# A change to a kernel

A Trainium2 kernel in raw Bass. Each change is traced through the code before it is run; then its result is given, and at the end why.

## The inputs

The reference program's inputs, by name, type and shape:

~~~text
L0_attn_x: float32 [16, 512, 128]
L0_attn_Wq: float32 [128, 128]
L0_attn_Wk: float32 [128, 128]
L0_attn_Wv: float32 [128, 128]
L0_attn_Wo: float32 [128, 128]
L0_attn_W_down_kv: float32 [128, 32]
L0_attn_W_up_k: float32 [32, 128]
L0_attn_W_up_v: float32 [32, 128]
L0_ffn_wq: float32 [128, 128]
L0_ffn_wk: float32 [128, 128]
L0_ffn_wv: float32 [128, 128]
L0_ffn_wo: float32 [128, 128]
L0_ffn_w_router: float32 [128, 8]
L0_ffn_wg: float32 [8, 128, 384]
L0_ffn_wu: float32 [8, 128, 384]
L0_ffn_wd: float32 [8, 384, 128]
L0_ffn_g1: float32 [128]
L0_ffn_g2: float32 [128]
~~~

## The kernel

This version passes the check below. Parts that the changes do not touch are left out, as marked.

~~~python
from contextlib import ExitStack
import numpy as np
import concourse.bass as bass
# ... lines 4 to 9 stand in the diff
P = 128
BATCH, SEQ, D = 16, 512, 128
HEADS, HD = 16, 8
QT = SEQ // P
LATENT = 32
# ... lines 15 to 24 stand in the diff
TERMS = 6
# ... lines 26 to 29 left out
Q_UP, K_DOWN, Q_DOWN, K_UP = range(4)
STACKS = {DECAYED: [Q_UP, Q_DOWN, K_DOWN, K_UP], CAUSAL: [Q_UP, K_DOWN]}
SPLIT_AT = {DECAYED: [(1, 2), (1, 5), (1, 8), (1, 11)], CAUSAL: [(1, 5), (2, 2)]}
NEAR_LOADS = 3
# ... lines 34 to 49 stand in the diff
    eng.wait_ge(sem, value)
def wait_apart(eng, passed, sem, value):
# ... lines 52 to 70 stand in the diff
    return (b, g - 2, par, ka) if ka else None
def flushed(b, g, par, ka, kp):
# ... lines 73 to 75 left out
def scored(b, g, par, ka, kp):
# ... lines 77 to 91 stand in the diff
        scaled = sb("scaled", [P, 4, SEQ])
        parts = sb("parts", [P, 4, 3, SEQ], BF16)
        values = [sb(f"values{i}", [P, QT, HEADS, HD + 1]) for i in range(2)]
        decay = sb("decay", [P, 2 * SEQ - P])
        grow = sb("grow", [P, SEQ])
        shrink = sb("shrink", [P, SEQ])
        causal = sb("causal", [P, SEQ])
        ident = sb("ident", [P, P])
# ... lines 100 to 103 left out
        x_in = sb("x_in", [P, QT, D])
        xn = sb("xn", [P, QT, D])
        xr = sb("xr", [P, QT, D])
        x_t = sb("x_t", [P, SEQ])
# ... lines 108 to 111 left out
        o_t = x_t
        junk = sb("junk", [P, 2, SEQ], BF16)
        bn = sb("bn", [P, QT, 6])
# ... lines 115 to 117 left out
        rstd = sb("rstd", [P, QT])
        rms = sb("rms", [P, QT])
        small = sb("small", [P, 4, QT])
# ... lines 121 to 128 left out
        wq = {DECAYED: sb("wq_a", [P, D]), CAUSAL: sb("wq_f", [P, D])}
        wk = {DECAYED: sb("wk_a", [P, D]), CAUSAL: sb("wk_f", [P, D])}
        wv = {DECAYED: sb("wv_a", [P, D]), CAUSAL: sb("wv_f", [P, D])}
# ... lines 132 to 137 stand in the diff
        score_b = [pb(f"score_b{i}", [P, 2 * SEQ]) for i in range(2)]
        heads_sum = pb("heads_sum", [P, SEQ])
        bank = pb("bank", [P, SEQ])
        bank_bf = bank[:, :].bitcast(BF16)
        sp_passed, dve_passed, pool_passed = sem("sp_passed"), sem("dve_passed"), sem("pool_passed")
        consts_loaded = sem("consts_loaded")
        wkv_loaded = sem("wkv_loaded")
        dve_setup = sem("dve_setup")
# ... lines 146 to 151 stand in the diff
        bn_done = sem("bn_done")
        moments_ready = sem("moments_ready")
        chain_done = sem("chain_done")
        xn_ready = sem("xn_ready")
        xr_ready = sem("xr_ready")
        xt_made, xt_taken = sem("xt_made"), sem("xt_taken")
        q_made, q_taken = sem("q_made"), sem("q_taken")
        k_made, k_taken = sem("k_made"), sem("k_taken")
        qrot_made, qrot_taken = sem("qrot_made"), sem("qrot_taken")
        krot_made, krot_taken = sem("krot_made"), sem("krot_taken")
        v_made, v_taken = sem("v_made"), sem("v_taken")
# ... lines 163 to 169 left out
        ln_stored = sem("ln_stored")
# ... lines 171 to 179 left out
        y_made, y_taken = sem("y_made"), sem("y_taken")
# ... lines 181 to 183 left out
        y_normed = sem("y_normed")
        residual_loaded = sem("residual_loaded")
        y_ready = sem("y_ready")
        y_stored = sem("y_stored")
        block = ctx.enter_context(nc.Block())
# ... lines 189 to 195 stand in the diff
        down = y[:, 0, 0:LATENT]
        wkv, wkv_t = y[:, 1, :], y[:, 2, :]
        down_t = y[0:LATENT, 3, :]
        @block.sync
        def _(sp):
# ... lines 201 to 246 left out
            def body(b, par, ka, kp, kn):
                p, q = b + 1, b - 1
# ... lines 249 to 260 stand in the diff
                    load_max_rows(scored(b, 0, par, ka, kp))
                if ka == DECAYED:
# ... lines 263 to 269 stand in the diff
                if ka == DECAYED:
                    load_far(b, 2, par)
                if kp:
                    if kn:
# ... lines 274 to 281 stand in the diff
                    for i in range(len(STACKS[kn])):
# ... lines 283 to 289 left out
                if ka:
                    load_max_rows(scored(b, 3, par, ka, kp))
                if kn == DECAYED:
# ... lines 293 to 302 stand in the diff
            pe.wait_ge(consts_loaded, 16 * len(CONSTS))
            pe.wait_ge(dve_setup, 3)
            nc.tensor.transpose(bank[:, 0:P], wkv, ident[:, :]).then_inc(fold_made, 1)
# ... lines 306 to 308 left out
            nc.tensor.matmul(bank[:, 0:P], down_t, up_k, start=True, stop=True).then_inc(fold_made, 1)
            pe.wait_ge(fold_taken, 3)
            nc.tensor.matmul(bank[:, 0:P], down_t, up_v, start=True, stop=True).then_inc(fold_made, 1)
# ... lines 312 to 317 stand in the diff
                wait(pe, a_maxed, n - 1)
# ... lines 319 to 366 left out
            def body(b, par, ka, kp, kn):
                p, q = b + 1, b - 1
                free = [(ot_taken, 4 * b - 3) if kp else (v_taken, b + 1) if ka else (fold_taken, 4)]
                def take_bank(taken, value):
                    wait(pe, *free[0])
                    free[0] = (taken, value)
                for g in range(GROUPS):
                    now, before = finishing(b, g, par, ka, kp), flushed(b, g, par, ka, kp)
                    maxed = scored(b, g, par, ka, kp)
                    for u in range(UNITS):
# ... lines 377 to 393 left out
                        if (g, u) == (0, 12) and kn:
                            take_bank(xt_taken, p + 1)
# ... lines 396 to 402 stand in the diff
                            last.then_inc(xt_made, 1)
                        if (g, u) == (0, 15) and kn:
                            take_bank(q_taken, p + 1)
                            pe.wait_ge(xt_taken, p + 1)
# ... lines 407 to 413 stand in the diff
                            take_bank(k_taken, p + 1)
# ... lines 415 to 421 stand in the diff
                            take_bank(v_taken, p + 1)
# ... lines 423 to 451 left out
        def _(act):
# ... lines 453 to 456 left out
            def body(b, par, ka, kp, kn):
                p, q = b + 1, b - 1
                for g in range(GROUPS):
                    now, before = finishing(b, g, par, ka, kp), flushed(b, g, par, ka, kp)
                    maxed = scored(b, g, par, ka, kp)
                    for u in range(UNITS):
# ... lines 463 to 476 left out
                        if u == 6 and before:
# ... lines 478 to 480 left out
                            nc.scalar.activation(heads_t[:, :], heads_sum[:, :], ACT.Copy).then_inc(pv_taken, 1)
                        if u == 5 and maxed:
                            mb, mg, _, kind = maxed
# ... lines 484 to 490 stand in the diff
                        if (g, u) == (0, 13) and kn:
                            act.wait_ge(xt_made, p + 1)
                            wait(act, v_made, p)
# ... lines 494 to 511 left out
                        if (g, u) == (2, 13) and kn:
                            act.wait_ge(v_made, p + 1)
                            wait(act, pv_done, 16 * b)
                            act.wait_ge(dve_setup, 8)
                            nc.scalar.activation(values[1 - par][:, :, :, 0:HD],
                                                 bank[:, :].rearrange("p (t h d) -> p t h d", t=QT, h=HEADS),
# ... lines 518 to 524 stand in the diff
        def _(dve):
            def link(n, ins):
                ins.then_inc(dve_setup, 1)
                dve.wait_ge(dve_setup, n)
# ... lines 529 to 532 left out
            link(3, nc.vector.tensor_tensor(wkv, wk_in, wv_in, ALU.add))
# ... lines 534 to 540 stand in the diff
                w3 = w[:, :].rearrange("p (h d) -> p h d", d=HD)
                nc.vector.tensor_scalar(rot[:, :, 0:half], w3[:, :, half:HD], -1.0, None, ALU.mult)
                last = nc.vector.tensor_copy(rot[:, :, half:HD], w3[:, :, 0:half])
            link(6, last)
# ... lines 545 to 557 stand in the diff
                            dve.wait_ge(k_made, p + 1)
# ... lines 559 to 562 left out
                            dve.wait_ge(scaled_ready, 4 * (p + 1))
# ... lines 564 to 570 stand in the diff
                              .then_inc(y_taken, 1)
# ... lines 572 to 595 left out
                        if (g, u) == (0, 7) and kn:
# ... lines 597 to 604 stand in the diff
                            last.then_inc(xn_ready, 1)
# ... lines 606 to 633 left out
                        if (g, u) == (1, 13) and kn == CAUSAL:
                            dve.wait_ge(k_made, p + 1)
# ... lines 636 to 642 stand in the diff
                            for i, (sg, su) in enumerate(SPLIT_AT[kn]):
                                if (g, u) == (sg, su + 1):
                                    dve.wait_ge(part0_ready, tensors_before(p, kn) + i + 1)
# ... lines 646 to 667 left out
        def _(pool):
# ... lines 669 to 705 left out
            def body(b, par, ka, kp, kn):
                p, q = b + 1, b - 1
                for g in range(GROUPS):
# ... lines 709 to 712 left out
                    for u in range(UNITS):
# ... lines 714 to 737 left out
                        if (g, u) == (0, 7) and kn == CAUSAL:
                            wait_apart(pool, pool_passed, chain_done, prep_chain(p, kn) + 6)
                            wait_apart(pool, pool_passed, xn_ready, p + 1)
                            wait_apart(pool, pool_passed, xt_made, p)
                            nc.gpsimd.tensor_tensor(xr[:, :, :], xn[:, :, :],
# ... lines 743 to 753 stand in the diff
                            for i, (sg, su) in enumerate(SPLIT_AT[kn]):
                                if (g, u) == (sg, su + 3):
                                    wait_apart(pool, pool_passed, part1_ready, tensors_before(p, kn) + i + 1)
# ... lines 757 to 771 left out
def experts_program(nc, t):
    ctx = ExitStack()
    with ctx:
        def sb(name, shape, dt=F32):
            return ctx.enter_context(nc.sbuf_tensor(name, shape, dt))
        def pb(name, shape, dt=F32):
            return ctx.enter_context(nc.psum_tensor(name, shape, dt))
        def sem(name):
            return ctx.enter_context(nc.semaphore(name))
        w_gate = sb("w_gate", [P, EXPERTS, HIDDEN])
        w_up = sb("w_up", [P, EXPERTS, HIDDEN])
        w_down = sb("w_down", [P, EXPERTS, HC, D])
# ... lines 784 to 786 left out
        lower = sb("lower", [P, EXPERTS, EXPERTS])
        half = sb("half", [P, QT])
# ... lines 789 to 791 left out
        x1 = [sb(f"x1_{i}", [P, QT, D]) for i in range(2)]
# ... lines 793 to 796 left out
        bn = sb("h_bn", [P, QT, 6])
        mom = sb("h_moments", [P, QT, 2])
# ... lines 799 to 804 left out
        top = sb("top", [P, QT])
# ... lines 806 to 810 left out
        total = sb("total", [P, QT])
        gate_ps = [pb(f"gate_ps{i}", [P, SEQ]) for i in range(2)]
        up_ps = [pb(f"up_ps{i}", [P, SEQ]) for i in range(2)]
        down_ps = [pb(f"down_ps{i}", [P, QT, D]) for i in range(2)]
# ... lines 815 to 821 stand in the diff
        rms_chain = sem("rms_chain")
# ... lines 823 to 838 left out
        block = ctx.enter_context(nc.Block())
# ... lines 840 to 842 left out
            return tensor[n].rearrange("(t p) d -> p t d", p=P)
# ... lines 844 to 852 stand in the diff
            sp.dma_start(eye[:, :], t["ident"]).then_inc(weights_loaded, 16)
            sp.dma_start(g2[:, :], t["g2"].rearrange("(d a) -> d a", a=1)).then_inc(weights_loaded, 16)
            sp.dma_start(router[:, :], t["w_router"]).then_inc(weights_loaded, 16)
            sp.dma_start(lower[:, :, :], t["lower"]).then_inc(weights_loaded, 16)
            sp.dma_start(h_in[0][:, :, :], rows(t["h"], 0)).then_inc(h_loaded, 16)
            sp.dma_start(w_gate[:, :, :], t["wg"].rearrange("x d h -> d x h")).then_inc(weights_loaded, 16)
            sp.dma_start(w_up[:, :, :], t["wu"].rearrange("x d h -> d x h")).then_inc(weights_loaded, 16)
            sp.dma_start(w_down[:, :, :, :], t["wd"].rearrange("x (c p) d -> p x c d", p=P))\
              .then_inc(weights_loaded, 16)
            def body(n, par, more):
                real = not (isinstance(n, int) and n < 0)
                if real:
                    wait_apart(sp, sp_passed, out_ready, n - 1)
                    wait_apart(sp, sp_passed, x1_loaded, 16 * n)
                    sp.dma_start(x1[par][:, :, :], rows(t["x1"], n)).then_inc(x1_loaded, 16)
                if more and real:
                    wait_apart(sp, sp_passed, down_taken, EXPERTS * n)
                    wait_apart(sp, sp_passed, h_loaded, 16 * (n + 1))
                    sp.dma_start(h_in[1 - par][:, :, :], rows(t["h"], n + 1)).then_inc(h_loaded, 16)
                if real:
                    wait_apart(sp, sp_passed, out_ready, n + 1)
                    sp.dma_start(rows(t["out"], n), acc[par][:, :, :]).then_inc(out_stored, 16)
            run_groups(sp, body)
            wait_apart(sp, sp_passed, out_stored, 16 * BATCH)
# ... lines 877 to 922 left out
        def _(act):
            act.wait_ge(weights_loaded, 16 * NW)
            def body(n, par, more):
                real = not (isinstance(n, int) and n < 0)
                for x in range(EXPERTS):
                    if x == 2 and more:
                        act.wait_ge(ht_made, n + 2)
                        wait(act, down_made, EXPERTS * n)
                        nc.scalar.activation(h_t[1 - par][:, :], turn_ps[:, :], ACT.Copy, scale=g2[:, 0:1])\
                          .then_inc(ht_taken, 1)
                    if x == 5 and more:
                        act.wait_ge(route_a, 2 * (n + 2))
                        wait(act, route_b, ROUTE * (n + 1))
                        nc.scalar.activation(e[:, :, :], e_in[:, :, :], ACT.Exp).then_inc(e_ready, 1)
                    if not real:
                        continue
                    for c in range(HC):
                        k = HC * (EXPERTS * n + x) + c
                        act.wait_ge(gate_made, k + 1)
                        wait(act, hidden_made, k - 1)
                        nc.scalar.activation(gated[(HC * x + c) % 2][:, :], gate_ps[(HC * x + c) % 2][:, :], ACT.Silu)\
                          .then_inc(gate_taken, 1)
            run_groups(act, body)
# ... lines 946 to 1038 left out
        def _(pool):
            nc.gpsimd.memset(half[:, :], -0.5).then_inc(half_ready, 1)
            wait_apart(pool, pool_passed, half_ready, 1)
            def body(n, par, more):
# ... lines 1043 to 1058 left out
                if real:
# ... lines 1060 to 1062 left out
                    nc.gpsimd.tensor_tensor(rstd2[:, :], small2[:, :], half[:, :], ALU.pow).then_inc(out_chain, 1)
                    wait_apart(pool, pool_passed, out_normed, n + 1)
                    wait_apart(pool, pool_passed, x1_loaded, 16 * (n + 1))
# ... lines 1066 to 1077 stand in the diff
          "L0_ffn_w_router": "w_router", "L0_ffn_wg": "wg", "L0_ffn_wu": "wu", "L0_ffn_wd": "wd",
          "L0_ffn_g1": "g1", "L0_ffn_g2": "g2"}
def tables():
    i = np.arange(SEQ, dtype=np.float64)
    off = np.arange(P)[:, None] - (np.arange(2 * SEQ - P)[None, :] - (SEQ - P))
# ... lines 1083 to 1087 left out
    causal = np.zeros((P, SEQ), np.float32)
    causal[:, SEQ - P:] = np.where(rows[None, :] > rows[:, None], NEG, 0.0)
    n = np.arange(EXPERTS)
    made = {
# ... lines 1092 to 1098 stand in the diff
    import concourse.bacc as bacc
# ... lines 1100 to 1110 left out
~~~

## The check

Each version is built for the chip and then run in the instruction-level simulator with its race detector on. The run must end, and the outputs must be finite and agree with the reference within bounds. A version can fail by a data race, a semaphore race, a deadlock, NaN or inf, wrong values, a read of memory that it has not written, or a refusal by the build. The simulator fills memory that was never written with NaN and refuses most reads of bytes that still belong to an earlier tile.

## Change 1, to the kernel above

~~~diff
--- before.py
+++ after.py
@@ -4,6 +4,7 @@
 from concourse import mybir
 F32 = mybir.dt.float32
 BF16 = mybir.dt.bfloat16
+I32 = mybir.dt.int32
 ALU = mybir.AluOpType
 ACT = mybir.ActivationFunctionType
 AX = mybir.AxisListType
@@ -15,10 +16,11 @@
 EXPERTS, HIDDEN = 8, 384
 HC = HIDDEN // P
 DECAY = 0.01 * 0.01
+CLAMP = 10000.0
+SCALE = float(1.0 / (np.sqrt(np.float32(D)) + 1e-8))
 LN_EPS, RMS_EPS = 1e-5, 1e-6
 NEG = -3.0e38
 DECAYED, CAUSAL = 1, 2
-NB = 2 * BATCH
 HEADS_PER_GROUP = 4
 GROUPS = HEADS // HEADS_PER_GROUP
 UNITS = HEADS_PER_GROUP * QT
@@ -34,16 +36,6 @@
 FAR_LOADS = 2
 MAX_LOADS = {DECAYED: 6, CAUSAL: 3}
 PREP_CHAIN = {DECAYED: 2, CAUSAL: 6}
-def tensors_before(p, kind):
-    return 4 * p if kind == DECAYED else 4 * BATCH + 2 * (p - BATCH)
-def max_loads(b, g, kind):
-    s = GROUPS * b + g
-    if kind == DECAYED:
-        return 16 * MAX_LOADS[DECAYED] * (s + 1)
-    n = GROUPS * BATCH
-    return 16 * (MAX_LOADS[DECAYED] * n + MAX_LOADS[CAUSAL] * (s - n + 1))
-def prep_chain(p, kind):
-    return 2 * p if kind == DECAYED else 2 * BATCH + 6 * (p - BATCH)
 def wait(eng, sem, value):
     if isinstance(value, int) and value <= 0:
         return
@@ -52,19 +44,6 @@
     wait(eng, sem, value)
     if not isinstance(value, int):
         eng.sem_inc(passed, 1)
-def run_stream(eng, body):
-    body(-1, 1, None, None, DECAYED)
-    body(0, 0, DECAYED, None, DECAYED)
-    with eng.Fori(0, (BATCH - 2) // 2) as i:
-        body(2 * i + 1, 1, DECAYED, DECAYED, DECAYED)
-        body(2 * i + 2, 0, DECAYED, DECAYED, DECAYED)
-    body(BATCH - 1, 1, DECAYED, DECAYED, CAUSAL)
-    body(BATCH, 0, CAUSAL, DECAYED, CAUSAL)
-    with eng.Fori(0, (BATCH - 2) // 2) as i:
-        body(2 * i + BATCH + 1, 1, CAUSAL, CAUSAL, CAUSAL)
-        body(2 * i + BATCH + 2, 0, CAUSAL, CAUSAL, CAUSAL)
-    body(NB - 1, 1, CAUSAL, CAUSAL, None)
-    body(NB, 0, None, CAUSAL, None)
 def finishing(b, g, par, ka, kp):
     if g < 2:
         return (b - 1, g + 2, 1 - par, kp) if kp else None
@@ -77,15 +56,46 @@
     if g == 0:
         return (b - 1, GROUPS - 1, 1 - par, kp) if kp else None
     return (b, g - 1, par, ka) if ka else None
-def attention_program(nc, t):
+def attention_program(nc, t, decayed, sems, bounded=None):
+    batches = decayed + BATCH
+    again = "" if decayed else "_again"
+    def tensors_before(p, kind):
+        return 4 * p if kind == DECAYED else 4 * decayed + 2 * (p - decayed)
+    def max_loads(b, g, kind):
+        s, n = GROUPS * b + g, GROUPS * decayed
+        if kind == DECAYED:
+            return 16 * MAX_LOADS[DECAYED] * (s + 1)
+        return 16 * (MAX_LOADS[DECAYED] * n + MAX_LOADS[CAUSAL] * (s - n + 1))
+    def prep_chain(p, kind):
+        return PREP_CHAIN[DECAYED] * (p if kind == DECAYED else decayed) + \
+            (0 if kind == DECAYED else PREP_CHAIN[CAUSAL] * (p - decayed))
+    def run_stream(eng, body):
+        body(-1, 1, None, None, DECAYED if decayed else CAUSAL)
+        for kind, first in ((DECAYED, 0), (CAUSAL, decayed)):
+            if kind == DECAYED and not decayed:
+                continue
+            body(first, 0, kind, DECAYED if first else None, kind)
+            if first == 0:
+                body(1, 1, kind, kind, kind)
+                body(2, 0, kind, kind, kind)
+                first = 2
+            pairs = (BATCH - 2 - first % BATCH) // 2
+            with eng.Fori(0, pairs) as i:
+                body(2 * i + first + 1, 1, kind, kind, kind)
+                body(2 * i + first + 2, 0, kind, kind, kind)
+            first += 2 * pairs + 1
+            body(first, 1, kind, kind, CAUSAL if kind == DECAYED else None)
+        body(batches, 0, None, CAUSAL, None)
     ctx = ExitStack()
     with ctx:
         def sb(name, shape, dt=F32):
-            return ctx.enter_context(nc.sbuf_tensor(name, shape, dt))
+            return ctx.enter_context(nc.sbuf_tensor(name + again, shape, dt))
         def pb(name, shape, dt=F32):
-            return ctx.enter_context(nc.psum_tensor(name, shape, dt))
+            return ctx.enter_context(nc.psum_tensor(name + again, shape, dt))
         def sem(name):
-            return ctx.enter_context(nc.semaphore(name))
+            if name not in sems:
+                sems[name] = nc.alloc_semaphore(name)
+            return sems[name]
         near = [sb(f"near{i}", [P, 2, HEADS, SEQ], BF16) for i in range(2)]
         far = sb("far", [P, 2, HEADS, SEQ], BF16)
         probs = sb("probs", [P, UNITS, SEQ + P])
@@ -132,6 +142,8 @@
         wo = {DECAYED: sb("wo_a", [P, D]), CAUSAL: sb("wo_f", [P, D])}
         wq_rot = sb("wq_rot", [P, HEADS, HD])
         wk_rot = sb("wk_rot", [P, HEADS, HD])
+        ones = sb("ones", [P, 1])
+        squares = sb("squares", [P, 2])
         def stacked(par, k):
             return near[par][:, k, :, :] if k < 2 else far[:, k - 2, :, :]
         score_a = [pb(f"score_a{i}", [P, SEQ]) for i in range(2)]
@@ -146,6 +158,7 @@
         pool_setup = sem("pool_setup")
         fold_made = sem("fold_made")
         fold_taken = sem("fold_taken")
+        squares_summed = sem("squares_summed")
         ones_loaded = sem("ones_loaded")
         rope_loaded = sem("rope_loaded")
         x_loaded = sem("x_loaded")
@@ -189,7 +202,8 @@
         CONSTS = [(ident, t["ident"]), (g1, t["g1"].rearrange("(d a) -> d a", a=1)),
                   (wq[DECAYED], t["Wq"]), (wo[DECAYED], t["Wo"]),
                   (wq[CAUSAL], t["wq"]), (wk[CAUSAL], t["wk"]), (wv[CAUSAL], t["wv"]),
-                  (wo[CAUSAL], t["wo"]), (grow, t["grow"]), (shrink, t["shrink"]),
+                  (wo[CAUSAL], t["wo"]), (grow, t["grow" if decayed else "cosines"]),
+                  (shrink, t["shrink" if decayed else "sines"]),
                   (decay, t["decay"]), (causal, t["causal"])]
         wk_in, wv_in = xr[:, 0, :], xr[:, 1, :]
         up_k, up_v = xr[0:LATENT, 2, :], xr[0:LATENT, 3, :]
@@ -249,12 +263,12 @@
                 if kn:
                     wait_apart(sp, sp_passed, xn_ready, p)
                     wait_apart(sp, sp_passed, y_ready, b - 1)
-                    if kn == CAUSAL:
-                        wait_apart(sp, sp_passed, y_stored, 16 * (p - BATCH + 1))
-                    src = t["x"][p] if kn == DECAYED else t["x1"][p - BATCH]
+                    if kn == CAUSAL and decayed:
+                        wait_apart(sp, sp_passed, y_stored, 16 * (p - decayed + 1))
+                    src = t["x"][p] if kn == DECAYED else t["x1"][p - decayed]
                     sp.dma_start(x_in[:, :, :], src.rearrange("(t p) d -> p t d", p=P)).then_inc(x_loaded, 16)
                 if kn == CAUSAL and ka == DECAYED:
-                    wait_apart(sp, sp_passed, k_taken, BATCH)
+                    wait_apart(sp, sp_passed, k_taken, decayed)
                     sp.dma_start(grow[:, :], t["cosines"]).then_inc(rope_loaded, 16)
                     sp.dma_start(shrink[:, :], t["sines"]).then_inc(rope_loaded, 16)
                 if kp:
@@ -263,7 +277,7 @@
                     load_far(b, 1, par)
                 if kn == CAUSAL:
                     wait_apart(sp, sp_passed, xn_ready, p + 1)
-                    sp.dma_start(t["ln_x1"][p - BATCH].rearrange("(t p) d -> p t d", p=P), xn[:, :, :])\
+                    sp.dma_start(t["ln_x1"][p - decayed].rearrange("(t p) d -> p t d", p=P), xn[:, :, :])\
                       .then_inc(ln_stored, 16)
                 if ka:
                     load_max_rows(scored(b, 1, par, ka, kp))
@@ -274,8 +288,8 @@
                         wait_apart(sp, sp_passed, xn_ready, p + 1)
                     wait_apart(sp, sp_passed, y_ready, q)
                     if kp == CAUSAL:
-                        wait_apart(sp, sp_passed, ln_stored, 16 * (q - BATCH + 1))
-                    src = t["x"][q] if kp == DECAYED else t["ln_x1"][q - BATCH]
+                        wait_apart(sp, sp_passed, ln_stored, 16 * (q - decayed + 1))
+                    src = t["x"][q] if kp == DECAYED else t["ln_x1"][q - decayed]
                     sp.dma_start(residual[:, :, :], src.rearrange("(t p) d -> p t d", p=P))\
                       .then_inc(residual_loaded, 16)
                 if kn:
@@ -293,10 +307,10 @@
                     load_far(p, 0, 1 - par)
                 if kp:
                     wait_apart(sp, sp_passed, y_ready, q + 1)
-                    dst = t["x1"][q] if kp == DECAYED else t["h"][q - BATCH]
+                    dst = t["x1"][q] if kp == DECAYED else t["h"][q - decayed]
                     sp.dma_start(dst.rearrange("(t p) d -> p t d", p=P), y[:, :, :]).then_inc(y_stored, 16)
             run_stream(sp, body)
-            wait_apart(sp, sp_passed, y_stored, 16 * NB)
+            wait_apart(sp, sp_passed, y_stored, 16 * batches)
             wait_apart(sp, sp_passed, ln_stored, 16 * BATCH)
         @block.tensor
         def _(pe):
@@ -312,6 +326,11 @@
             pe.wait_ge(fold_taken, 4)
             pe.wait_ge(dve_setup, 8)
             pe.wait_ge(ones_loaded, 48)
+            if decayed:
+                pe.wait_ge(dve_setup, 9)
+                nc.tensor.matmul(score_a[1][0:1, 0:2], ones[:, :], squares[:, :], start=True, stop=True)\
+                  .then_inc(squares_summed, 1)
+                pe.wait_ge(dve_setup, 10)
             def score_for_max(b, par, kind, g, u):
                 j, qt = divmod(u, QT)
                 h, n = HEADS_PER_GROUP * g + j, 64 * b + UNITS * g + u
@@ -396,7 +415,7 @@
                             if kn == DECAYED:
                                 pe.wait_ge(xn_ready, p + 1)
                             else:
-                                pe.wait_ge(xr_ready, p - BATCH + 1)
+                                pe.wait_ge(xr_ready, p - decayed + 1)
                             src = xn if kn == DECAYED else xr
                             for qt in range(QT):
                                 last = nc.tensor.transpose(bank[:, P * qt:P * (qt + 1)], src[:, qt, :], ident[:, :])
@@ -407,7 +426,7 @@
                             nc.tensor.matmul(bank[:, :], wq[kn][:, :], x_t[:, :], start=True, stop=True)\
                               .then_inc(q_made, 1)
                         if (g, u) == (1, 1) and kn == CAUSAL:
-                            take_bank(qrot_taken, p - BATCH + 1)
+                            take_bank(qrot_taken, p - decayed + 1)
                             nc.tensor.matmul(bank[:, :], wq_rot[:, :, :].rearrange("p h d -> p (h d)"), x_t[:, :],
                                              start=True, stop=True).then_inc(qrot_made, 1)
                         if (g, u) == ((1, 1) if kn == DECAYED else (1, 12)) and kn:
@@ -415,7 +434,7 @@
                             nc.tensor.matmul(bank[:, :], wk[kn][:, :], x_t[:, :], start=True, stop=True)\
                               .then_inc(k_made, 1)
                         if (g, u) == (1, 15) and kn == CAUSAL:
-                            take_bank(krot_taken, p - BATCH + 1)
+                            take_bank(krot_taken, p - decayed + 1)
                             nc.tensor.matmul(bank[:, :], wk_rot[:, :, :].rearrange("p h d -> p (h d)"), x_t[:, :],
                                              start=True, stop=True).then_inc(krot_made, 1)
                         if (g, u) == (2, 12) and kn:
@@ -484,7 +503,7 @@
                             s = GROUPS * mb + mg
                             act.wait_ge(maxt_made, s + 1)
                             if not (isinstance(mb, int) and s == 0):
-                                kb = DECAYED if isinstance(mb, int) and s <= GROUPS * BATCH else kind
+                                kb = DECAYED if isinstance(mb, int) and s <= GROUPS * decayed else kind
                                 act.wait_ge(max_rows_loaded, max_loads(mb, mg - 1, kb))
                             nc.scalar.activation(max_t[:, :], bank_bf[0:3 * HEADS_PER_GROUP, 0:SEQ], ACT.Copy)\
                               .then_inc(maxt_taken, 1)
@@ -518,7 +537,7 @@
                                                  ACT.Copy).then_inc(v_taken, 1)
                         if (g, u) == (3, 0) and kp:
                             act.wait_ge(oo_made, q + 1)
-                            act.wait_ge(v_made, min(p + 1, NB) if isinstance(p, int) else p + 1)
+                            act.wait_ge(v_made, min(p + 1, batches) if isinstance(p, int) else p + 1)
                             nc.scalar.activation(o_t[:, :], bank[:, :], ACT.Copy).then_inc(oo_taken, 1)
             run_stream(act, body)
         @block.vector
@@ -534,7 +553,7 @@
             dve.wait_ge(consts_loaded, 16 * len(CONSTS))
             link(4, nc.vector.tensor_copy(ident_bf[:, :], ident[:, :]))
             nc.vector.tensor_scalar(wq[DECAYED][:, :], wq[DECAYED][:, :],
-                                    float(1.0 / (np.sqrt(np.float32(D)) + 1e-8)), None, ALU.mult)
+                                    SCALE, None, ALU.mult)
             link(5, nc.vector.tensor_scalar(wq[CAUSAL][:, :], wq[CAUSAL][:, :], HD ** -0.5, None, ALU.mult))
             half = HD // 2
             for rot, w in ((wq_rot, wq[CAUSAL]), (wk_rot, wk[CAUSAL])):
@@ -545,13 +564,26 @@
             nc.vector.memset(heads_sum[:, :], 0.0)
             link(7, nc.vector.memset(values[0][:, :, :, :], 1.0))
             link(8, nc.vector.memset(values[1][:, :, :, :], 1.0))
+            if decayed:
+                nc.vector.memset(ones[:, :], 1.0)
+                dve.wait_ge(fold_taken, 4)
+                for i, w in enumerate((wq[DECAYED], wk[DECAYED])):
+                    last = nc.vector.tensor_tensor_reduce(out=junk[:, i, 0:D], in0=w[:, :], in1=w[:, :], scale=1.0,
+                                                          scalar=0.0, op0=ALU.mult, op1=ALU.add,
+                                                          accum_out=squares[:, i:i + 1])
+                link(9, last)
+                dve.wait_ge(squares_summed, 1)
+                link(10, nc.vector.tensor_copy(squares[0:1, :], score_a[1][0:1, 0:2]))
+                link(11, nc.vector.tensor_tensor(squares[0:1, 0:1], squares[0:1, 0:1], squares[0:1, 1:2], ALU.mult))
+                link(12, nc.vector.tensor_scalar(bounded[:, :], squares[0:1, 0:1], float((CLAMP / 2 / D) ** 2), None,
+                                                 ALU.is_lt))
             def body(b, par, ka, kp, kn):
                 p, q = b + 1, b - 1
                 for g in range(GROUPS):
                     before = flushed(b, g, par, ka, kp)
                     for u in range(UNITS):
                         if (g, u) == (1, 3) and kn == CAUSAL:
-                            dve.wait_ge(qrot_made, p - BATCH + 1)
+                            dve.wait_ge(qrot_made, p - decayed + 1)
                             nc.vector.tensor_tensor(scaled[:, 2, :], bank[:, :], shrink[:, :], ALU.mult)\
                               .then_inc(qrot_taken, 1)
                         if (g, u) == (1, 3) and kn == DECAYED:
@@ -564,7 +596,7 @@
                             dve.sem_inc(k_taken, 1)
                         if (g, u) == (3, 3) and kp == CAUSAL:
                             dve.wait_ge(y_made, q + 1)
-                            dve.wait_ge(y_stored, 16 * q)
+                            wait(dve, y_stored, 16 * q)
                             dve.wait_ge(residual_loaded, 16 * (q + 1))
                             nc.vector.tensor_tensor(y[:, :, :].rearrange("p t d -> p (t d)"), bank[:, :],
                                                     residual[:, :, :].rearrange("p t d -> p (t d)"), ALU.add)\
@@ -597,8 +629,8 @@
                             wait_apart(dve, dve_passed, chain_done, prep_chain(p, kn) + 2)
                             wait(dve, xt_made, p)
                             if kn == CAUSAL:
-                                wait(dve, ln_stored, 16 * (p - BATCH))
-                                wait(dve, xr_ready, p - BATCH)
+                                wait(dve, ln_stored, 16 * (p - decayed))
+                                wait(dve, xr_ready, p - decayed)
                             for i in range(QT):
                                 last = nc.vector.tensor_scalar(xn[:, i, :], x_in[:, i, :], moments[:, i, 0:1],
                                                                rstd[:, i:i + 1], ALU.subtract, ALU.mult)
@@ -636,7 +668,7 @@
                             nc.vector.tensor_tensor(scaled[:, 1, :], bank[:, :], grow[:, :], ALU.mult)\
                               .then_inc(k_taken, 1)
                         if (g, u) == (2, 0) and kn == CAUSAL:
-                            dve.wait_ge(krot_made, p - BATCH + 1)
+                            dve.wait_ge(krot_made, p - decayed + 1)
                             nc.vector.tensor_tensor(scaled[:, 3, :], bank[:, :], shrink[:, :], ALU.mult)\
                               .then_inc(krot_taken, 1)
                         if kn:
@@ -743,11 +775,11 @@
                                                     rms[:, :].unsqueeze(2).to_broadcast([P, QT, D]), ALU.mult)\
                               .then_inc(xr_ready, 1)
                         if (g, u) == (1, 3) and kn == CAUSAL:
-                            wait_apart(pool, pool_passed, qrot_taken, p - BATCH + 1)
+                            wait_apart(pool, pool_passed, qrot_taken, p - decayed + 1)
                             nc.gpsimd.tensor_tensor(scaled[:, 0, :], scaled[:, 0, :], scaled[:, 2, :], ALU.add)\
                               .then_inc(scaled_ready, 1)
                         if (g, u) == (2, 1) and kn == CAUSAL:
-                            wait_apart(pool, pool_passed, krot_taken, p - BATCH + 1)
+                            wait_apart(pool, pool_passed, krot_taken, p - decayed + 1)
                             nc.gpsimd.tensor_tensor(scaled[:, 1, :], scaled[:, 1, :], scaled[:, 3, :], ALU.add)\
                               .then_inc(scaled_ready, 1)
                         if kn:
@@ -815,7 +847,7 @@
         turn_ps = pb("turn_ps", [P, SEQ])
         logits = pb("logits", [P, QT, EXPERTS])
         weights_loaded = sem("weights_loaded")
-        sp_passed, dve_passed, pool_passed = sem("sp_passed"), sem("dve_passed"), sem("pool_passed")
+        sp_passed, dve_passed, pool_passed = sem("moe_sp_passed"), sem("moe_dve_passed"), sem("moe_pool_passed")
         half_ready = sem("half_ready")
         h_loaded = sem("h_loaded")
         prep_dve = sem("prep_dve")
@@ -844,9 +876,11 @@
         def run_groups(eng, body):
             body(-1, 1, True)
             body(0, 0, True)
-            with eng.Fori(0, (BATCH - 2) // 2) as i:
-                body(2 * i + 1, 1, True)
-                body(2 * i + 2, 0, True)
+            body(1, 1, True)
+            body(2, 0, True)
+            with eng.Fori(0, (BATCH - 4) // 2) as i:
+                body(2 * i + 3, 1, True)
+                body(2 * i + 4, 0, True)
             body(BATCH - 1, 1, False)
         @block.sync
         def _(sp):
@@ -1066,12 +1100,250 @@
                     nc.gpsimd.tensor_tensor(acc[par][:, :, :], acc[par][:, :, :], x1[par][:, :, :], ALU.add)\
                       .then_inc(out_ready, 1)
             run_groups(pool, body)
+def clipped_attention_program(nc, t, sems):
+    ctx = ExitStack()
+    with ctx:
+        def sb(name, shape, dt=F32):
+            return ctx.enter_context(nc.sbuf_tensor("c_" + name, shape, dt))
+        def pb(name, shape, dt=F32):
+            return ctx.enter_context(nc.psum_tensor("c_" + name, shape, dt))
+        def sem(name):
+            return ctx.enter_context(nc.semaphore("c_" + name))
+        ident = sb("ident", [P, P])
+        true_decay = sb("true_decay", [P, 2 * SEQ - P])
+        wq, wk, wv, wo = (sb(name, [P, D]) for name in ("wq", "wk", "wv", "wo"))
+        wkv = sb("wkv", [P, D])
+        w_down = sb("w_down", [P, LATENT])
+        up_k, up_v = sb("up_k", [LATENT, D]), sb("up_v", [LATENT, D])
+        half = sb("half", [P, QT])
+        x_in, xn, y, v = (sb(name, [P, QT, D]) for name in ("x_in", "xn", "y", "v"))
+        x_t, q_t, sum_t, k_t, o_t = (sb(name, [P, SEQ]) for name in ("x_t", "q_t", "sum_t", "k_t", "o_t"))
+        latent_t = sb("latent_t", [LATENT, SEQ])
+        bn, mom = sb("bn", [P, QT, 6]), sb("mom", [P, QT, 2])
+        small, rstd = sb("small", [P, QT]), sb("rstd", [P, QT])
+        q_h, k_h = sb("q_h", [HD, SEQ]), sb("k_h", [HD, SEQ])
+        v_h, o_h = sb("v_h", [P, QT, HD]), sb("o_h", [P, QT, HD])
+        o = sb("o", [P, QT, D])
+        probs = sb("probs", [P, SEQ])
+        probs_t = sb("probs_t", [P, QT, P])
+        top, total, share = sb("top", [P, 1]), sb("total", [P, 1]), sb("share", [P, 1])
+        turn_ps, q_ps, wide_ps, v_ps = (pb(name, [P, SEQ]) for name in ("turn_ps", "q_ps", "wide_ps", "v_ps"))
+        latent_ps = pb("latent_ps", [LATENT, SEQ])
+        score_ps = pb("score_ps", [P, SEQ])
+        o_ps = pb("o_ps", [P, QT, HD])
+        sp_passed, dve_passed, pool_passed = sem("sp_passed"), sem("dve_passed"), sem("pool_passed")
+        consts_loaded, weights_added, half_ready = sem("consts_loaded"), sem("weights_added"), sem("half_ready")
+        batch_free = sem("batch_free")
+        x_loaded, stats_ready, chain_done = sem("x_loaded"), sem("stats_ready"), sem("chain_done")
+        xn_ready = sem("xn_ready")
+        turned, turn_taken = sem("turned"), sem("turn_taken")
+        projected, projection_taken = sem("projected"), sem("projection_taken")
+        projections_stored, head_loaded = sem("projections_stored"), sem("head_loaded")
+        scored, softmax_steps, exped = sem("scored"), sem("softmax_steps"), sem("exped")
+        probs_turned, turned_taken = sem("probs_turned"), sem("turned_taken")
+        head_summed, head_taken, head_stored = sem("head_summed"), sem("head_taken"), sem("head_stored")
+        o_loaded = sem("o_loaded")
+        y_normed = sem("y_normed")
+        y_made, y_taken = sem("y_made"), sem("y_taken")
+        y_ready, x1_stored = sem("y_ready"), sem("x1_stored")
+        STEPS = 8
+        block = ctx.enter_context(nc.Block())
+        CONSTS = [(ident, t["ident"]), (true_decay, t["true_decay"]), (wq, t["Wq"]), (wk, t["Wk"]), (wv, t["Wv"]),
+                  (wo, t["Wo"]), (w_down, t["Down"]), (up_k, t["Up_k"]), (up_v, t["Up_v"])]
+        def each_batch(eng, before, head, after):
+            with eng.Fori(0, BATCH) as b:
+                before(b)
+                if head:
+                    with eng.Fori(0, HEADS) as h:
+                        head(b, h, b * HEADS + h)
+                after(b)
+        @block.sync
+        def _(sp):
+            for dst, src in CONSTS:
+                sp.dma_start(dst[:, :], src).then_inc(consts_loaded, 16)
+            sp.sem_inc(batch_free, 1)
+            def before(b):
+                wait_apart(sp, sp_passed, batch_free, b + 1)
+                sp.dma_start(x_in[:, :, :], t["x"][b].rearrange("(t p) d -> p t d", p=P)).then_inc(x_loaded, 16)
+                wait_apart(sp, sp_passed, projection_taken, 5 * b + 5)
+                sp.dma_start(t["kept_q"], q_t[:, :]).then_inc(projections_stored, 16)
+                sp.dma_start(t["kept_k"], k_t[:, :]).then_inc(projections_stored, 16)
+                sp.dma_start(t["kept_v"].rearrange("(t p) d -> p t d", p=P), v[:, :, :])\
+                  .then_inc(projections_stored, 16)
+                wait_apart(sp, sp_passed, projections_stored, 48 * b + 48)
+            def head(b, h, n):
+                sp.dma_start(q_h[:, :], t["kept_q"].rearrange("(h d) s -> h d s", d=HD)[h]).then_inc(head_loaded, 16)
+                sp.dma_start(k_h[:, :], t["kept_k"].rearrange("(h d) s -> h d s", d=HD)[h]).then_inc(head_loaded, 16)
+                sp.dma_start(v_h[:, :, :], t["kept_v"].rearrange("(t p) (h d) -> h p t d", p=P, d=HD)[h])\
+                  .then_inc(head_loaded, 16)
+                wait_apart(sp, sp_passed, head_taken, n + 1)
+                sp.dma_start(t["kept_o"].rearrange("(t p) (h d) -> h p t d", p=P, d=HD)[h], o_h[:, :, :])\
+                  .then_inc(head_stored, 16)
+                wait_apart(sp, sp_passed, head_stored, 16 * n + 16)
+            def after(b):
+                sp.dma_start(o[:, :, :], t["kept_o"].rearrange("(t p) d -> p t d", p=P)).then_inc(o_loaded, 16)
+                wait_apart(sp, sp_passed, y_ready, b + 1)
+                sp.dma_start(t["x1"][b].rearrange("(t p) d -> p t d", p=P), y[:, :, :]).then_inc(x1_stored, 16)
+                wait_apart(sp, sp_passed, x1_stored, 16 * b + 16)
+                sp.sem_inc(batch_free, 1)
+            each_batch(sp, before, head, after)
+            sp.wait_ge(x1_stored, 16 * BATCH)
+        @block.tensor
+        def _(pe):
+            pe.wait_ge(consts_loaded, 16 * len(CONSTS))
+            pe.wait_ge(weights_added, 1)
+            def before(b):
+                pe.wait_ge(xn_ready, b + 1)
+                for i in range(QT):
+                    last = nc.tensor.transpose(turn_ps[:, P * i:P * (i + 1)], xn[:, i, :], ident[:, :])
+                last.then_inc(turned, 1)
+                pe.wait_ge(turn_taken, 2 * b + 1)
+                nc.tensor.matmul(q_ps[:, :], wq[:, :], x_t[:, :], start=True, stop=True).then_inc(projected, 1)
+                nc.tensor.matmul(wide_ps[:, :], wkv[:, :], x_t[:, :], start=True, stop=True).then_inc(projected, 1)
+                pe.wait_ge(projection_taken, 5 * b + 2)
+                nc.tensor.matmul(latent_ps[:, :], w_down[:, :], sum_t[:, :], start=True, stop=True)\
+                  .then_inc(projected, 1)
+                pe.wait_ge(projection_taken, 5 * b + 3)
+                nc.tensor.matmul(wide_ps[:, :], up_k[:, :], latent_t[:, :], start=True, stop=True)\
+                  .then_inc(projected, 1)
+                for i in range(QT):
+                    last = nc.tensor.matmul(v_ps[:, P * i:P * (i + 1)], latent_t[:, P * i:P * (i + 1)], up_v[:, :],
+                                            start=True, stop=True)
+                last.then_inc(projected, 1)
+            def head(b, h, n):
+                pe.wait_ge(head_loaded, 48 * n + 48)
+                for qt in range(QT):
+                    m = QT * n + qt
+                    nc.tensor.matmul(score_ps[:, :], q_h[:, P * qt:P * (qt + 1)], k_h[:, :], start=True, stop=True)\
+                      .then_inc(scored, 1)
+                    pe.wait_ge(softmax_steps, STEPS * m + STEPS)
+                    for kt in range(QT):
+                        last = nc.tensor.transpose(turn_ps[:, P * kt:P * (kt + 1)], probs[:, P * kt:P * (kt + 1)],
+                                                   ident[:, :])
+                    last.then_inc(probs_turned, 1)
+                    pe.wait_ge(turned_taken, m + 1)
+                    for kt in range(QT):
+                        last = nc.tensor.matmul(o_ps[:, qt, :], probs_t[:, kt, :], v_h[:, kt, :],
+                                                start=(kt == 0), stop=(kt == QT - 1))
+                last.then_inc(head_summed, 1)
+            def after(b):
+                pe.wait_ge(o_loaded, 16 * b + 16)
+                for i in range(QT):
+                    last = nc.tensor.transpose(turn_ps[:, P * i:P * (i + 1)], o[:, i, :], ident[:, :])
+                last.then_inc(turned, 1)
+                pe.wait_ge(turn_taken, 2 * b + 2)
+                for i in range(QT):
+                    last = nc.tensor.matmul(wide_ps[:, P * i:P * (i + 1)], o_t[:, P * i:P * (i + 1)], wo[:, :],
+                                            start=True, stop=True)
+                last.then_inc(y_made, 1)
+            each_batch(pe, before, head, after)
+        @block.scalar
+        def _(act):
+            def before(b):
+                act.wait_ge(turned, 2 * b + 1)
+                nc.scalar.activation(x_t[:, :], turn_ps[:, :], ACT.Copy).then_inc(turn_taken, 1)
+                flat_v = v[:, :, :].rearrange("p t d -> p (t d)")
+                for i, (dst, src) in enumerate(((q_t[:, :], q_ps[:, :]), (sum_t[:, :], wide_ps[:, :]),
+                                                (latent_t[:, :], latent_ps[:, :]), (k_t[:, :], wide_ps[:, :]),
+                                                (flat_v, v_ps[:, :]))):
+                    act.wait_ge(projected, 5 * b + i + 1)
+                    nc.scalar.activation(dst, src, ACT.Copy).then_inc(projection_taken, 1)
+            def head(b, h, n):
+                for qt in range(QT):
+                    m = QT * n + qt
+                    act.wait_ge(softmax_steps, STEPS * m + 5)
+                    nc.scalar.activation(probs[:, :], probs[:, :], ACT.Exp).then_inc(exped, 1)
+                    act.wait_ge(probs_turned, m + 1)
+                    nc.scalar.activation(probs_t[:, :, :].rearrange("p t k -> p (t k)"), turn_ps[:, :], ACT.Copy)\
+                      .then_inc(turned_taken, 1)
+                act.wait_ge(head_summed, n + 1)
+                nc.scalar.activation(o_h[:, :, :], o_ps[:, :, :], ACT.Copy).then_inc(head_taken, 1)
+            def after(b):
+                act.wait_ge(turned, 2 * b + 2)
+                nc.scalar.activation(o_t[:, :], turn_ps[:, :], ACT.Copy).then_inc(turn_taken, 1)
+                act.wait_ge(y_made, b + 1)
+                nc.scalar.activation(y[:, :, :].rearrange("p t d -> p (t d)"), wide_ps[:, :], ACT.Copy)\
+                  .then_inc(y_taken, 1)
+            each_batch(act, before, head, after)
+        @block.vector
+        def _(dve):
+            dve.wait_ge(consts_loaded, 16 * len(CONSTS))
+            nc.vector.tensor_tensor(wkv[:, :], wk[:, :], wv[:, :], ALU.add).then_inc(weights_added, 1)
+            dve.wait_ge(half_ready, 1)
+            def normalise(dst, src, value, done):
+                for i in range(QT):
+                    last = nc.vector.bn_stats(bn[:, i, :], src[:, i, :])
+                last.then_inc(stats_ready, 1)
+                wait_apart(dve, dve_passed, stats_ready, 2 * value - 1)
+                for i in range(QT):
+                    last = nc.vector.bn_aggr(mom[:, i, :], bn[:, i, :])
+                last.then_inc(stats_ready, 1)
+                dve.wait_ge(chain_done, 2 * value)
+                for i in range(QT):
+                    last = nc.vector.tensor_scalar(dst[:, i, :], src[:, i, :], mom[:, i, 0:1], rstd[:, i:i + 1],
+                                                   ALU.subtract, ALU.mult)
+                last.then_inc(done, 1)
+            def before(b):
+                dve.wait_ge(x_loaded, 16 * b + 16)
+                normalise(xn, x_in, 2 * b + 1, xn_ready)
+            def head(b, h, n):
+                for qt in range(QT):
+                    m = QT * n + qt
+                    k = STEPS * m
+                    dve.wait_ge(scored, m + 1)
+                    nc.vector.tensor_scalar(probs[:, :], score_ps[:, :], SCALE, None, ALU.mult)\
+                      .then_inc(softmax_steps, 1)
+                    dve.wait_ge(softmax_steps, k + 1)
+                    nc.vector.tensor_scalar(probs[:, :], probs[:, :], -CLAMP, CLAMP, ALU.max, ALU.min)\
+                      .then_inc(softmax_steps, 1)
+                    dve.wait_ge(softmax_steps, k + 2)
+                    nc.vector.tensor_tensor(probs[:, :], probs[:, :],
+                                            true_decay[:, SEQ - P - P * qt:2 * SEQ - P - P * qt], ALU.mult)\
+                      .then_inc(softmax_steps, 1)
+                    dve.wait_ge(softmax_steps, k + 3)
+                    nc.vector.reduce_max(top[:, :], probs[:, :], AX.X).then_inc(softmax_steps, 1)
+                    dve.wait_ge(softmax_steps, k + 4)
+                    nc.vector.tensor_tensor(probs[:, :], probs[:, :], top[:, :].to_broadcast([P, SEQ]),
+                                            ALU.subtract).then_inc(softmax_steps, 1)
+                    dve.wait_ge(exped, m + 1)
+                    nc.vector.reduce_sum(total[:, :], probs[:, :], AX.X).then_inc(softmax_steps, 1)
+                    dve.wait_ge(softmax_steps, k + 6)
+                    nc.vector.reciprocal(share[:, :], total[:, :]).then_inc(softmax_steps, 1)
+                    dve.wait_ge(softmax_steps, k + 7)
+                    nc.vector.tensor_tensor(probs[:, :], probs[:, :], share[:, :].to_broadcast([P, SEQ]), ALU.mult)\
+                      .then_inc(softmax_steps, 1)
+            def after(b):
+                dve.wait_ge(y_taken, b + 1)
+                normalise(o, y, 2 * b + 2, y_normed)
+                dve.wait_ge(y_normed, b + 1)
+                nc.vector.tensor_tensor(y[:, :, :], o[:, :, :], x_in[:, :, :], ALU.add).then_inc(y_ready, 1)
+            each_batch(dve, before, head, after)
+        @block.gpsimd
+        def _(pool):
+            for used in sems.values():
+                pool.sem_clear(used)
+            nc.gpsimd.memset(half[:, :], -0.5).then_inc(half_ready, 1)
+            wait_apart(pool, pool_passed, half_ready, 1)
+            def deviation(value):
+                wait_apart(pool, pool_passed, stats_ready, 2 * value)
+                nc.gpsimd.tensor_scalar(small[:, :], mom[:, :, 1], LN_EPS, None, ALU.add).then_inc(chain_done, 1)
+                wait_apart(pool, pool_passed, chain_done, 2 * value - 1)
+                nc.gpsimd.tensor_tensor(rstd[:, :], small[:, :], half[:, :], ALU.pow).then_inc(chain_done, 1)
+            each_batch(pool, lambda b: deviation(2 * b + 1), None, lambda b: deviation(2 * b + 2))
 def sandwich_kernel(nc, t):
     t["scratch"] = nc.dram_tensor("split_terms", (2, 4, HEADS, HD, TERMS, SEQ), BF16, kind="Internal").ap()
     for name in ("x1", "ln_x1", "h"):
         t[name] = nc.dram_tensor(f"kept_{name}", (BATCH, SEQ, D), F32, kind="Internal").ap()
-    attention_program(nc, t)
-    experts_program(nc, t)
+    for name, shape in (("kept_q", (D, SEQ)), ("kept_k", (D, SEQ)), ("kept_v", (SEQ, D)), ("kept_o", (SEQ, D))):
+        t[name] = nc.dram_tensor(name, shape, F32, kind="Internal").ap()
+    with nc.sbuf_tensor("scores_bounded", [1, 1], I32) as bounded:
+        sems = {}
+        attention_program(nc, t, BATCH, sems, bounded)
+        flag = nc.values_load(bounded[0:1, 0:1], skip_runtime_bounds_check_because="a comparison made it, 0 or 1")
+        with nc.If(flag < 1):
+            clipped_attention_program(nc, t, sems)
+            attention_program(nc, t, 0, sems)
+        experts_program(nc, t)
 _NAMES = {"L0_attn_x": "x", "L0_attn_Wq": "Wq", "L0_attn_Wk": "Wk", "L0_attn_Wv": "Wv", "L0_attn_Wo": "Wo",
           "L0_attn_W_down_kv": "Down", "L0_attn_W_up_k": "Up_k", "L0_attn_W_up_v": "Up_v",
           "L0_ffn_wq": "wq", "L0_ffn_wk": "wk", "L0_ffn_wv": "wv", "L0_ffn_wo": "wo",
@@ -1092,7 +1364,7 @@
         "ident": np.eye(P), "decay": decay,
         "grow": np.broadcast_to(np.exp(DECAY * i), (P, SEQ)), "shrink": np.broadcast_to(np.exp(-DECAY * i), (P, SEQ)),
         "cosines": np.tile(np.cos(emb).T, (HEADS, 1)), "sines": np.tile(np.sin(emb).T, (HEADS, 1)),
-        "causal": causal, "lower": np.broadcast_to((n[None, :] < n[:, None]), (P, EXPERTS, EXPERTS)),
+        "causal": causal, "true_decay": np.exp(-DECAY * np.abs(off)), "lower": np.broadcast_to((n[None, :] < n[:, None]), (P, EXPERTS, EXPERTS)),
     }
     return {k: np.ascontiguousarray(v, dtype=np.float32) for k, v in made.items()}
 def kernel(**inputs):
~~~

### Trace

1. Hunks in order.
- Constants: `I32`, `CLAMP`, `SCALE` added; `NB` removed.
- Helpers: `tensors_before`, `max_loads`, `prep_chain`, `run_stream` move inside `attention_program`, and the first three use `decayed` where they used `BATCH`; trips 1, 2 are peeled.
- `sb`/`pb` get a name suffix; `sem` now uses `nc.alloc_semaphore` cached in `sems`.
- New SBUF `ones` [128,1], `squares` [128,2]; new semaphore `squares_summed`.
- `CONSTS`: the source of `grow`/`shrink` depends on `decayed`.
- SP, PE, ACT, DVE, Pool bodies: `BATCH` becomes `decayed`, `NB` becomes `batches`.
- PE setup: new matmul into `score_a[1][0:1, 0:2]`, waits `dve_setup` 9 and 10.
- DVE setup: memset `ones`, two `tensor_tensor_reduce` into `junk`/`squares`, links 9 to 12, writes `bounded`.
- DVE: `wait(dve, y_stored, 16 * q)`.
- Experts: three semaphores renamed; `run_groups` peels trips 1, 2.
- New `clipped_attention_program`; `sandwich_kernel` gains `values_load`, `nc.If`, four DRAM tensors; table `true_decay`.

2. Helpers at `decayed` = 16. `tensors_before`: 4·16 + 2(p−16), as before. `max_loads`: n = 4·16 = 64, as before. `prep_chain`: DECAYED gives 2p; CAUSAL gives 2·16 + 6(p−16). All three match the removed formulas, and `batches` = 32 = `NB`. Every `p - decayed` hunk is numerically unchanged in the first call.

3. `run_stream` by hand. `body(-1, 1, None, None, DECAYED)`. DECAYED, first 0: `body(0,0,D,None,D)`, `body(1,1)`, `body(2,0)`, first = 2, pairs = (16−2−2)//2 = 6. The loop gives 3,4 at i=0, 9,10 at i=3, 13,14 at i=5. first = 2+12+1 = 15: `body(15,1,D,D,CAUSAL)`. CAUSAL, first 16: `body(16,0,C,D,C)`, pairs = 14//2 = 7, trips 17..30, then `body(31,1,C,C,None)`, `body(32,0,None,C,None)`. Sequence and parities equal the old ones.

4. Does making b = 1, 2 Python integers change a wait? `wait` skips only values ≤ 0, and at b = 1, 2 the values it skips are 0, which a `wait_ge` would pass anyway; `wait_apart` drops `sem_inc(passed, 1)` for integers, and no printed line waits on a `passed` semaphore. `kb`: at b = 1, 2 an integer mb gives DECAYED, equal to `kind`. `min(p + 1, batches)` at p = 2, 3 gives 3, 4. `run_groups`: −1, 0, 1, 2, loop of 6 pairs covering 3..14, then 15; complete. `wait(dve, y_stored, 16 * q)` runs with q ≥ 16, so it still waits.

5. `dve_setup` now climbs to 12. The waits for 3 and 8 are `>=` on a counter incremented by one engine in order, so each is still met by the same link. No cycle: DVE waits `fold_taken` 4, which PE also waits for in passing code before needing `dve_setup` 8, and links 7, 8 come before the new DVE wait. PE: `dve_setup` 9, matmul, `squares_summed`; DVE copies, link 10 frees PE.

6. Writers before the new reads. `wq[DECAYED]` is loaded under `consts_loaded` and scaled in place by a `tensor_scalar` with no increment; links 5 to 8, each an increment on a later DVE instruction followed by a wait, lie between it and the new read. The Trainium skill, "PSUM — Partial Sum Buffer", gives the VectorE queue as strict FIFO. `wk[DECAYED]` is not in `CONSTS`; it comes from the fold, and `dve.wait_ge(fold_taken, 4)` precedes the read. The copying lines are left out.

7. `ones`, `squares[:, 0]`: written without their own increments, before `last`, which carries link 9; PE waits for 9. The same pattern (`last.then_inc`) covers earlier DVE writes through the queue order of step 6. One point remains: the Trainium skill, "VectorE: DVE Perf Modes", treats an op with an accumulator output as two instructions, the main one and an accumulator read. Whether `then_inc` on `last` rides the accumulator read is not printed. If it rides the main one, PE's read of `squares[:, 1]` is unordered.

8. Is the reduce legal? Both inputs are the same fp32 SBUF tensor from partition 0; `out=junk[:, i, 0:D]` is BF16 while `accum_out` is F32. The two reduces write disjoint bytes: `junk[:, 0]`/`junk[:, 1]`, `squares` columns 0/1. Whether the builder accepts this call and a BF16 `out` on an adding op, the Trainium skill does not say; the accumulated operand itself is fp32.

9. Does the new `junk` write collide with another engine? It precedes link 9. PE starts its stream only after `dve_setup` 10, so any ACT use that follows a score matmul is ordered behind it. A use by ACT or Pool in trip −1 that depends on no PE work would not be; those lines are left out.

10. The matmul: lhsT `ones` [128,1], rhs `squares` [128,2], output [1,2] fp32 at partition 0, `start=True`, one bank. DVE reads it after `squares_summed` 1 and overwrites `squares[0:1, :]` after PE's read has completed. PE's next write of `score_a[1]` is behind `pe.wait_ge(dve_setup, 10)`. Links 10, 11 order the same-engine read-after-write steps. `bounded` is I32 in SBUF, receiving a 0/1 comparison.

11. The flag. Threshold (10000/2/128)² = 39.06² ≈ 1526. With `wq` scaled by 1/√128, its square sum is divided by 128; for weights of variance 1/128 it is about 1, and the folded `wk` sum is of order hundreds at most. Flag 1 and a skipped branch are likely; the input scale is not printed. `values_load` follows the closed block of `attention_program`; its internals are not printed.

12. The branch is still built. PSUM in the clipped program: `turn_ps`, `q_ps`, `wide_ps`, `v_ps`, `latent_ps`, `score_ps` one 2 KiB bank each, `o_ps` 128 B: 7 of 8. Its SBUF is under 40 KiB. Attention SBUF grows by three small tensors (`ones`, `squares`, `bounded`); `near` 64 KiB, `far` 32 KiB, `probs` 40 KiB, `parts` 12 KiB, `scaled` 8 KiB are visible, the total cannot be formed. Attention semaphores are no longer released: roughly 70, plus 29 clipped or 28 expert ones, below 256, less any reserved.

13. If the branch ran: `turn_ps` reuse is closed by `turned_taken` m+1 and `turn_taken`; `probs` rewrite waits `scored`, issued after `turned_taken`; `o_ps` rewrite is behind `head_loaded`, which SP issues after `head_taken`; `softmax_steps` gets 8 increments per m, matching `STEPS`. With `decayed` = 0, trips 0..2 are integers, and x1 stores finish before the block ends.

14. Weighing. The executed path differs from the passing one by the setup chain of steps 5 to 10 and the flag load; no fault is certain. The riskiest new access is PE's read of `squares`, closed by `link(9, last)` and `pe.wait_ge(dve_setup, 9)`. Possible failures, in order met: a build refusal (reduce call, `nc.If` around blocks, SBUF room), then a race on `squares[:, 1]`, `junk` or `bounded`. None is shown by printed lines, so a pass is the forecast.

Verdict before the run: it passes the check (chance of passing: 60 in 100).

### Result

The version passed the check.

## Why change 1 passed

A near version failed with a data race:

~~~text
RaceCondition: Single-core race (core 0)
WRITE(w_gate) without proper synchronization with prior op READ(scores_bounded) which is Activation_sequencer instruction #7107, but this WRITE is only synchronized with Activation_sequencer instructions through #7105. The current op is SDMA packets on HWDGE queue of SP (qSPDynamicHW) engines 0,1,2,3,4,5,6,7,8,9,10,11,12,13,14,15 (#1227 on engine 0).
Prior Instruction I-16833 : ACT TensorLoad out=[R[Activation_tmp_load_scores_bounded_16831]] in=[dt.int32@scores_bounded_set:[[1, 1], [1, 1]]] 
[cut]
~~~

From that version to this one:

~~~diff
--- before.py
+++ after.py
@@ -1344,5 +1344,5 @@
             clipped_attention_program(nc, t, sems)
             attention_program(nc, t, 0, sems)
-    experts_program(nc, t)
+        experts_program(nc, t)
 _NAMES = {"L0_attn_x": "x", "L0_attn_Wq": "Wq", "L0_attn_Wk": "Wk", "L0_attn_Wv": "Wv", "L0_attn_Wo": "Wo",
           "L0_attn_W_down_kv": "Down", "L0_attn_W_up_k": "Up_k", "L0_attn_W_up_v": "Up_v",
~~~

The easiest place to break was the lifetime of the new flag `scores_bounded`. `nc.values_load(bounded[0:1, 0:1], ...)` reads it with a `TensorLoad` on the Activation sequencer, after the `attention_program` block has closed.

The near version called `experts_program(nc, t)` outside `with nc.sbuf_tensor("scores_bounded", [1, 1], I32) as bounded:`. The four bytes were freed, and `w_gate`, the first tensor that `experts_program` allocates, took them: the message pairs WRITE(w_gate) with READ(scores_bounded). The write is `sp.dma_start(w_gate[:, :, :], t["wg"]...)`, and no wait stands before it in the printed SP lines. The message says it was synchronised with the Activation sequencer only through #7105, while the load is #7107.

The deciding rule comes from the message and the code: a freed SBUF address may be handed to the next tensor, and a new writer must be ordered after the old tensor's last reader on every engine. Here the indented call keeps `bounded` allocated while the expert tensors are placed, so none overlaps it, and no printed line writes `bounded` after link 12. The original kernel had no flag read between the two programs. In the branch SP waits on `projection_taken`, which the Activation engine raises after its load, yet the report shows SP's write synchronised only through #7105, so the branch was likely skipped; `clipped_attention_program` is then not shown run.

On a chip. No chip run of this version is shown, and a pass in the simulator leaves that open.

The trace in hindsight. The trace reached the pass without its real cause: it named PE's read of `squares` as riskiest. Step 11 examined only the ordering before `values_load`, never who writes those bytes afterwards, and did not cite the indentation of `experts_program(nc, t)`; step 14 listed a race on `bounded` only as a possible failure. Step 12 miscounts the semaphores of `clipped_attention_program`: the printed lines make 31, not 29, which does not change its conclusion. Steps 2 to 5 and 10 recount correctly. Steps 6, 7, 9 and 11 rested on left-out lines or builder internals, step 11 also on a guessed weight scale. The result settles the build doubts (reduce call, `nc.If`, SBUF, semaphores) and, in the simulator, the races on `squares[:, 1]` and `junk`. Step 13 is likely not run.

To carry over. When a change reads an SBUF flag with `values_load` between two raw Bass programs, check that the flag's `with` scope still encloses the next program's allocations, or that the first write to reused bytes waits for each engine's load.
